# A change to a kernel

A Trainium2 kernel in raw Bass. Each change is traced through the code before it is run; then its result is given, and at the end why.

## The inputs

From the reference program:

~~~python
kernel_name = 'mk_prb_d2_jaxref_r4_d24a75'
~~~

The reference program's inputs, by name, type and shape:

~~~text
L0_attn_x: float32 [2, 2048, 256]
L0_attn_Wq: float32 [256, 256]
L0_attn_bq: float32 [256]
L0_attn_Wk: float32 [256, 256]
L0_attn_bk: float32 [256]
L0_attn_Wv: float32 [256, 256]
L0_attn_bv: float32 [256]
L0_attn_gamma: float32 [256]
L0_attn_beta: float32 [256]
L0_ffn_Wr: float32 [256, 8]
L0_ffn_br: float32 [8]
L0_ffn_W1: float32 [8, 256, 256]
L0_ffn_b1: float32 [8, 256]
L0_ffn_W2: float32 [8, 256, 256]
L0_ffn_b2: float32 [8, 256]
L1_attn_w_qkv: float32 [256, 768]
L1_attn_w_proj: float32 [256, 256]
L1_ffn_router_weight: float32 [16, 256]
L1_ffn_e_bias: float32 [16]
L1_ffn_gate_w: float32 [16, 128, 256]
L1_ffn_up_w: float32 [16, 128, 256]
L1_ffn_down_w: float32 [16, 256, 128]
L1_ffn_sh_gate_w: float32 [256, 256]
L1_ffn_sh_up_w: float32 [256, 256]
L1_ffn_sh_down_w: float32 [256, 256]
~~~

## The kernel

This version passes the check below. Parts that the changes do not touch are left out, as marked.

~~~python
from contextlib import ExitStack
import concourse.bass as bass
from concourse import mybir
P = 128
ALU = mybir.AluOpType
ACT = mybir.ActivationFunctionType
AX = mybir.AxisListType
F32 = mybir.dt.float32
BF16 = mybir.dt.bfloat16
I32 = mybir.dt.int32
U32 = mybir.dt.uint32
class Steps:
# ... lines 13 to 42 left out
def wait(eng, sem, value):
    if not (isinstance(value, int) and value <= 0):
        eng.wait_ge(sem, value)
# ... lines 46 to 50 left out
    for l, (acc, src, out) in each:
        lanes(l, tt, acc, src[:, :, 0:16], src[:, :, 16:32], ALU.add)
    for i in range(2, parts[0][1].shape[2] // 16):
        for l, (acc, src, out) in each:
            lanes(l, tt, acc, acc, src[:, :, 16 * i:16 * i + 16], ALU.add)
    for l, (acc, src, out) in each:
        lanes(l, tt, acc[:, :, 0:4], acc[:, :, 0:4], acc[:, :, 4:8], ALU.add)
    for l, (acc, src, out) in each:
        lanes(l, tt, acc[:, :, 8:12], acc[:, :, 8:12], acc[:, :, 12:16], ALU.add)
    for l, (acc, src, out) in each:
        lanes(l, tt, acc[:, :, 0:4], acc[:, :, 0:4], acc[:, :, 8:12], ALU.add)
    for l, (acc, src, out) in each:
        lanes(l, tt, acc[:, :, 4:6], acc[:, :, 0:4:2], acc[:, :, 1:4:2], ALU.add)
    for l, (acc, src, out) in each:
# ... lines 65 to 103 left out
def first_weights(nc, w, beta, C, E, ctx):
    K = C // P
    sb = lambda name, shape: ctx.enter_context(nc.sbuf_tensor(name, shape, F32))
# ... lines 107 to 112 left out
    def load(eng):
        eng.dma_start(wr[:], w["Wr"].rearrange("(k p) e -> p k e", p=P)).then_inc(w_in, 16)
        eng.dma_start(br[:], w["br"].unsqueeze(0)).then_inc(w_in, 16)
        for dst, name in ((wq, "Wq"), (wk, "Wk"), (wv, "Wv")):
            eng.dma_start(dst[:], w[name].rearrange("(k p) n -> p k n", p=P)).then_inc(w_in, 16)
        for dst, name in ((bq, "bq"), (bk, "bk")):
            eng.dma_start(dst[:], w[name].rearrange("(k p) -> p k", p=P),
                          allow_slow_non_contiguous=True).then_inc(w_in, 16)
        eng.dma_start(bv[:], w["bv"].unsqueeze(0).to_broadcast([P, C])).then_inc(w_in, 16)
        eng.dma_start(bt[:], beta.unsqueeze(0).to_broadcast([P, C])).then_inc(w_in, 16)
    return (wq, wk, wv, bq, bk, bv, bt, wr, br, w_in), load
def norm_and_project(nc, x_dram, xn_dram, mask_dram, kbias_dram, w, shared, load_ahead, x_space, qs_dram, ks_dram, vs_dram, ffn_dram, B, T, C, HEADS,
                     HV, ctx):
    sb = lambda name, shape, dt=F32: ctx.enter_context(nc.sbuf_tensor(name, shape, dt))
    ps = lambda name, shape, dt=F32: ctx.enter_context(nc.psum_tensor(name, shape, dt))
    sem = lambda name: nc.alloc_semaphore(name=name)
    K = C // P
    TT = 4
    CH = TT * P
    NT = B * T // P
    HT = NT // B
    N = B * T // CH
    NB = N // B
    D = C // HEADS
# ... lines 137 to 172 left out
    pq = ps("b_pq", [P, 2, CH])
# ... lines 174 to 199 left out
    with nc.Block() as block:
        @block.sync
        def _(sp):
# ... lines 203 to 209 left out
            def load_experts(b):
                sp.wait_ge(idx_ok, b + 1)
                for s in range(SLOTS):
# ... lines 213 to 218 left out
                    sp.dma_start(b2[:, n], w["b2"][bass.ds(e, 1)].to_broadcast([P, C])).then_inc(exp_in[b], 16)
            def store(c):
                b, u = divmod(c, NB)
                for i in range(4):
                    sp.wait_ge(parts_ok, c * 4 + (i + 1))
                    dst = (qs_dram, ks_dram)[i // 2]
# ... lines 225 to 232 left out
                    for to, src in rows:
                        sp.dma_start(to, src).then_inc(parts_out[i], 16)
# ... lines 235 to 250 left out
            HB = kbias_dram.shape[0] // B
            for b in range(B):
                dst = kbias_dram[b * HB:(b + 1) * HB].rearrange("h (t p) -> t h p", p=P)
                sp.dma_start(dst, kb[b * HT:(b + 1) * HT].unsqueeze(1).to_broadcast([HT, HB, P])).then_inc(stored, 16)
# ... lines 255 to 359 left out
        def _(act):
            def centre(b):
                act.wait_ge(mean_ok, b + 1)
                for t in range(b * HT, b * HT + HT):
                    nc.scalar.activation(c_[:, t, :], x[:, t, :], ACT.Identity, bias=st[:, NM, t:t + 1], scale=1.0).then_inc(centred, 1)
# ... lines 365 to 367 left out
            def quotient(t0):
                for t in (t0, t0 + 1):
                    act.wait_ge(root_ok, t // HT + 1)
                    wait(act, xn_ok, t - 3)
                    nc.scalar.activation(q0[:, t % 4, :], c_[:, t, :], ACT.Copy, scale=st[:, REC, t:t + 1]).then_inc(quot_ok, 1)
            def take_turned(n):
                act.wait_ge(t_ok, n + 1)
                for k in range(K):
                    nc.scalar.copy(xT[:, n % 2, k, :], pT[:, k, :]).then_inc(xT_ok, 1)
            def take(c):
                for i in range(4):
# ... lines 379 to 381 left out
                    nc.scalar.activation(qf[:, i, :], pq[:, i % 2, :], ACT.Relu, bias=bias,
                                         scale=0.25 if i < 2 else 1.0).then_inc(qf_ok, 1)
                    act.wait_ge(qf_ok, c * 4 + (i + 1))
                    wait(act, parts_out[i], c * 64)
                    nc.scalar.copy(parts[:, i, 0, :], qf[:, i, :]).then_inc(hi_ok, 1)
            def hidden(c):
                b = c // NB
                act.wait_ge(exp_in[b], 16 * 4 * SLOTS)
                for i in range(4):
# ... lines 391 to 395 left out
                    nc.scalar.copy(parts[:, i, 1, :], r[:, i, :]).then_inc(mid_ok, 1)
# ... lines 397 to 426 left out
        def _(dve):
# ... lines 428 to 487 left out
            def biased(c):
                wait(dve, va_ok, c * 2)
                for i in range(2):
                    dve.wait_ge(pv_ok, c * 4 + (i + 1))
                    tt(vb[:, i], pv[:, i], bv[:].unsqueeze(1).to_broadcast([P, 2, C]), ALU.add).then_inc(vb_ok, 1)
            def output(c):
# ... lines 494 to 500 left out
                for i in range(2):
                    dve.wait_ge(pv_ok, c * 4 + (2 + i + 1))
                    stt(fo[:, c % 2, 2 * i:2 * i + 2, :], pv[:, i], 0.5,
                        b2h[:, b:b + 1, :].to_broadcast([P, 2, C]), ALU.mult, ALU.add).then_inc(fo_ok, 1)
# ... lines 505 to 539 left out
def attention(nc, qs_dram, ks_dram, vs_dram, kbias_dram, mask_dram, att_dram, slots_dram, x_dram, xn_dram, ffn_dram, gamma, x1_dram,
              ahead_a, ahead_r, B, T, C, HEADS, HV, ctx):
    sb = lambda name, shape, dt=F32: ctx.enter_context(nc.sbuf_tensor(name, shape, dt))
    ps = lambda name, shape, dt=F32: ctx.enter_context(nc.psum_tensor(name, shape, dt))
    sem = lambda name: nc.alloc_semaphore(name=name)
    D = C // HEADS
# ... lines 546 to 549 left out
    KT = T // P
# ... lines 551 to 568 left out
    NG, N1 = len(groups), len(first)
# ... lines 570 to 574 left out
    width = [sum(p[2] for p in g[1]) + 64 for g in groups]
# ... lines 576 to 578 left out
    def plan():
# ... lines 580 to 644 left out
    TT, NCH, NQB = 4, KT // 4, NQ // B
# ... lines 646 to 648 left out
    mean, diff, var, root, one, scale = (sb(f"c_{n}", [P, KT]) for n in ("mean", "diff", "var", "root", "one", "scale"))
# ... lines 650 to 687 left out
    with nc.Block() as block:
        @block.sync
        def _(sp):
# ... lines 691 to 714 left out
            sp.dma_start(G[:], gamma.unsqueeze(0).to_broadcast([P, C])).then_inc(g_in, 16)
# ... lines 716 to 718 left out
            for kind, n, a, hh in steps:
# ... lines 720 to 723 left out
                elif kind == "values" and a == NG - 1 and n + 2 < NQ:
                    sp.wait_ge(values_ok, (n + 1) * NG)
# ... lines 726 to 731 left out
        def _(pool):
# ... lines 733 to 781 left out
            for n in range(NQ):
                pool.wait_ge(values_ok, (n + 1) * NG)
# ... lines 784 to 796 left out
        def _(pe):
# ... lines 798 to 811 left out
            for kind, n, a, hh in steps:
# ... lines 813 to 845 left out
                elif kind == "values":
# ... lines 847 to 851 left out
                    pe.wait_ge(exp_ok, (n * NG + a + 1) * HQ)
                    for kt, q0, qn, at in pieces:
                        for h in range(HQ):
                            mm = nc.tensor.matmul(po[HV * h:HV * h + HV, q0:q0 + qn], vh[:, s, kt, h, :],
                                                  prob[:, a % NP, h, at:at + qn], start=(kt == 0),
                                                  stop=(a in last and kt == pieces[-1][0]),
                                                  tile_position=(0, HV * h))
# ... lines 859 to 866 left out
        def _(act):
            for kind, n, g, hh in steps:
# ... lines 869 to 873 left out
                if hh == 0:
                    wait(act, values_ok, n * NG + g - (NP - 1))
                nc.scalar.activation(prob[:, g % NP, hh, 0:w], pst[:, u % NS, 0:w], ACT.Exp).then_inc(exp_ok, 1)
        @block.vector
        def _(dve):
# ... lines 879 to 885 left out
            def ahead_statistics(src, i):
                for t in (2 * i, 2 * i + 1):
                    ins = nc.vector.bn_stats(stats[:, t, :], src[:, t, :])
# ... lines 889 to 901 left out
            def ahead_scale():
# ... lines 903 to 907 left out
                step_a(nc.vector.reciprocal(scale[:], one[:]))
            def ahead_normalise(src, i):
                for t in (2 * i, 2 * i + 1):
                    ins = ts(A_[:, t, :], src[:, t, :], mean[:, t:t + 1], scale[:, t:t + 1], ALU.subtract, ALU.mult)
                if i == KT // 2 - 1:
                    step_a(ins)
            def ahead_residual(c, i):
                if i == 0:
                    if c == 0:
                        dve.wait_ge(g_in, 16)
                    step_a(tt(ahead_a[:, c], ahead_a[:, c], G[:].unsqueeze(1).to_broadcast([P, TT, C]), ALU.mult))
# ... lines 919 to 921 left out
            H = KT // 2
            def ahead(i):
# ... lines 924 to 927 left out
                elif i == H:
                    ahead_variance(1e-8)
                elif i == H + 1:
                    ahead_scale()
                elif i < 2 * H + 2:
                    ahead_normalise(A_, i - H - 2)
                elif i < 3 * H + 2:
                    ahead_residual(*divmod(i - 2 * H - 2, 2))
                elif i < 4 * H + 2:
                    ahead_statistics(R_, i - 3 * H - 2)
                elif i == 4 * H + 2:
                    ahead_variance(1e-5)
                elif i == 4 * H + 3:
# ... lines 941 to 943 left out
            LAST = max(j for j, s in enumerate(steps) if s[0] in ("first", "max", "rows"))
            tall = [2] * H + [6, 9] + [2] * H
            tall = tall + [4] * H + tall
            after = [j for j, s in enumerate(steps) if s[0] == "score" and j > LAST]
            due = {j: sum(tall) * (i + 1) / (len(after) - 10) for i, j in enumerate(after)}
            slices = used = 0
            for j, (kind, n, a, hh) in enumerate(steps):
# ... lines 951 to 956 left out
                if kind == "first":
# ... lines 958 to 967 left out
                    else:
                        nc.vector.tensor_reduce(mx[:, fh:fh + 2, qt, part], pf[:, slot, :, 0:kn], AX.X, ALU.max).then_inc(max_ok, 1)
                elif kind == "max":
                    of, base = slice(4 * a, 4 * a + 4), (n * NB + a) * 5
                    if hh == 0:
                        dve.wait_ge(max_ok, n * N1 + done_at[a] + 1)
                        nc.vector.tensor_reduce(nm[:, :, of], mx[:, :, of, :], AX.X, ALU.max).then_inc(chain, 1)
# ... lines 975 to 978 left out
                    elif hh == 2:
                        nc.vector.tensor_copy(msp[:, :, 0, :], nm[:, :, of]).then_inc(chain, 1)
                    elif hh == 3:
                        tt(nr[:, :, of], nm[:, :, of], msp[:, :, 0, :], ALU.subtract).then_inc(chain, 1)
                    elif hh == 4:
                        nc.vector.tensor_copy(msp[:, :, 1, :], nr[:, :, of]).then_inc(chain, 1)
                    elif hh == 5:
                        tt(msp[:, :, 2, :], nr[:, :, of], msp[:, :, 1, :], ALU.subtract).then_inc(split_ok, 1)
                elif kind == "rows":
# ... lines 988 to 990 left out
                elif kind == "take":
                    dve.wait_ge(values_ok, n * NG + (last[a] + 1))
                    wait(dve, turn_ok, n * NB + a)
                    nc.vector.tensor_copy(osb[:], po[:]).then_inc(take_ok, 1)
                elif kind == "turn":
# ... lines 996 to 1005 left out
                    dst = att[:, n % 2, a * 4:a * 4 + 4, :].rearrange("p t (h d) -> p t h d", d=D)
                    tt(dst, o[:, :, :, 0:D], rec[:].unsqueeze(3).to_broadcast([P, 4, HQ, D]), ALU.mult).then_inc(att_ok, 1)
            assert slices == len(tall) == 5 * H + 4
def join_and_project(nc, x_dram, xn_dram, att_dram, ffn_dram, gamma, x1_dram, rows_dram, turned_dram, wqkv, router_w, ahead, QT, KT,
                     V1, QL, KL, prob, spare, B, T, C, M, ctx):
    sb = lambda name, shape, dt=F32: ctx.enter_context(nc.sbuf_tensor(name, shape, dt))
    ps = lambda name, shape, dt=F32: ctx.enter_context(nc.psum_tensor(name, shape, dt))
    sem = lambda name: nc.alloc_semaphore(name=name)
    K, TT = C // P, 4
    CH = TT * P
# ... lines 1016 to 1035 left out
    pq = ps("e_pq", [P, 2, CH])
# ... lines 1037 to 1056 left out
    N = B * NCH
# ... lines 1058 to 1064 left out
    with nc.Block() as block:
        @block.sync
        def _(sp):
# ... lines 1068 to 1081 left out
            sp.dma_start(G[:], gamma.unsqueeze(0).to_broadcast([P, C])).then_inc(w_in, 16)
# ... lines 1083 to 1100 left out
        def _(act):
# ... lines 1102 to 1106 left out
            def normalise(i, src, dst, done):
                def body(m):
# ... lines 1109 to 1113 left out
                    for t in range(TT):
                        ins = nc.scalar.activation(dst[:, s, t, :], src[:, s, t, :], ACT.Identity, bias=nb[:, i, s, t:t + 1],
                                                   scale=nq[:, i, s, t:t + 1])
                    ins.then_inc(done, 1)
                return body
            def take(n):
# ... lines 1120 to 1123 left out
                nc.scalar.copy(xs[:, n % 2], pT[:]).then_inc(xs_ok, 1)
            def take_queries(n):
# ... lines 1126 to 1128 left out
                for i in range(2):
                    act.wait_ge(pq_ok, n * 4 + (i + 1))
                    nc.scalar.activation(QT[:, b * K + i, u * CH:(u + 1) * CH], pq[:, i, :], ACT.Copy,
                                         scale=0.25).then_inc(q_ok, 1)
                for i in range(2):
                    act.wait_ge(pq_ok, n * 4 + (2 + i + 1))
                    nc.scalar.copy(KT[:, b * K + i, u * CH:(u + 1) * CH], pq[:, i, :]).then_inc(k_ok, 1)
            def take_values(n):
                b, u = divmod(n, NCH)
                for i in range(2):
                    act.wait_ge(pv_ok, n * 2 + (i + 1))
                    dst = V1[:, b, :, u * TT + 2 * i:u * TT + 2 * i + 2, :].rearrange("p q t e -> p t q e")
                    nc.scalar.copy(dst, pv[:, i].rearrange("p t (q e) -> p t q e", q=NP)).then_inc(v_ok, 1)
# ... lines 1142 to 1155 left out
        def _(pe):
            pe.wait_ge(id_ok, 1)
            def turn(n):
                wait(pe, xs_ok, n)
                if n < NCH:
                    src = ahead[:, n]
                else:
                    pe.wait_ge(y1_ok, n - NCH + 1)
                    src = y1[:, n % 2]
                for k in range(K):
                    for t in range(TT):
                        mm = nc.tensor.transpose(pT[:, k, t * P:(t + 1) * P], src[:, t, k * P:(k + 1) * P], ident[:])
                mm.then_inc(turn_ok, 1)
            def products(n):
# ... lines 1170 to 1173 left out
                for i in range(4):
# ... lines 1175 to 1178 left out
                    for k in range(K):
                        mm = nc.tensor.matmul(pq[:, i % 2, :], w[:, k, i * P:(i + 1) * P], xs[:, s, k, :],
# ... lines 1181 to 1200 left out
            for i in range(2 * K):
                for k in range(K):
                    mm = nc.tensor.matmul(pq[:, 0, i * P:(i + 1) * P], w[:, k, i * P:(i + 1) * P], xl[:, k, :], start=(k == 0),
# ... lines 1204 to 1206 left out
        def _(dve):
# ... lines 1208 to 1210 left out
            def statistics(step, src, i, s, eps):
                for t in range(TT):
                    ins = nc.vector.bn_stats(stats[:, i, t, :], src[:, t, :])
# ... lines 1214 to 1245 left out
            def sum_up(m):
# ... lines 1247 to 1253 left out
                step(tt(o[:, s], o[:, s], G[:].unsqueeze(1).to_broadcast([P, TT, C]), ALU.mult))
# ... lines 1255 to 1262 left out
            def pool_rows(n):
                b, u = divmod(n, NCH)
                dve.wait_ge(xs_ok, n + 1)
                for k in range(K):
                    nc.vector.tensor_reduce(xl[:, k, b * M + u * (CH // L):b * M + (u + 1) * (CH // L)],
                                            xs[:, n % 2, k, :].rearrange("p (l n) -> p l n", n=L), AX.X, ALU.add).then_inc(ls_ok, 1)
            in_turn([(2, NCH, second_norm), (1, NCH, normed_attention), (0, NCH, attended), (1, N, pool_rows), (1, NCH, sum_up)])
            dve.wait_ge(lm_ok, 1)
            for i in range(2 * K):
                dst = (QL, KL)[i // K][:].rearrange("p (b k) m -> p k b m", k=K)[:, i % K]
                ts(dst, pq[:, 0, i * P:(i + 1) * P].rearrange("p (b m) -> p b m", m=M), (0.25, 1.0)[i // K], None,
                   ALU.mult).then_inc(lm_out, 1)
            dve.wait_ge(lm_out, 2 * K)
def landmarks_and_kernel3(nc, QL, KL, KS, KTb, Vb, VTb, qbd, KT, V1, tbd, second_e3t, e_bias, comb, rank, picked, ends, ahead, place, share, GR, TOPG, TOPK, SCALE, T, M, D, NPR, ctx):
    sb = lambda name, shape, dt=F32: ctx.enter_context(nc.sbuf_tensor(name, shape, dt))
    ps = lambda name, shape, dt=F32: ctx.enter_context(nc.psum_tensor(name, shape, dt))
# ... lines 1279 to 1294 left out
    pt = ps("t_pt", [P, 2, 4, P])
    pu = ps("t_pu", [P, P])
    pw = ps("t_pw", [P, 512])
    id0, id_ok, c_ok = sem("t_id0"), sem("t_id_ok"), sem("t_c_ok")
    chain_p = sem("t_chain_p")
    s3_ok, mx_ok, ex_ok, tr_ok, ta_ok, u_ok, uc_ok, w_ok, rs_ok, ts_ok, o_ok, mh_ok = (
        sem(f"t_{n}") for n in ("s3_ok", "mx_ok", "ex_ok", "tr_ok", "ta_ok", "u_ok", "uc_ok", "w_ok",
# ... lines 1302 to 1320 left out
    pairs_of = lambda i: pt[:, i].rearrange("p a b -> p (a b)")
# ... lines 1322 to 1327 left out
    d2 = sb("l_d2", [P, NPR, M])
    e2 = sb("l_e2", [P, NPR, M])
    kb = sb("l_kb", [P, NPR, P])
    mx, sm, cm = (sb(f"l_{n}", [P, NPR]) for n in ("mx", "sm", "cm"))
# ... lines 1332 to 1334 left out
    marks = pt[:].rearrange("p a b c -> p (a b c)").rearrange("p (n m) -> p n m", m=M)
    turned_marks = pt[:].rearrange("p a b c -> p (a b) c")
    HALF = NPR // 2
    DEPTH = 4
    with nc.Block() as block:
        @block.sync
        def _(sp):
            sp.dma_start(eb[:], e_bias.unsqueeze(0).to_broadcast([P, E])).then_inc(r_in, 16)
        @block.gpsimd
        def _(pool):
# ... lines 1345 to 1375 left out
            nc.gpsimd.tensor_tensor(VTb[:], e2[:], over(cm[:], M), ALU.mult)
            pool.wait_ge(kt_ok, 4)
            nc.gpsimd.tensor_tensor(Vb[:], KTb[:], over(cm[:], M), ALU.mult)
        @block.tensor
        def _(pe):
            def mark_products(n, bm, r):
                if n == 0:
                    pe.wait_ge(q_ok, BM)
                    pe.wait_ge(ks_ok, 1)
                    for a in range(NPR):
# ... lines 1386 to 1421 left out
            def turn(n, bm, r):
# ... lines 1423 to 1425 left out
                elif n == 1:
                    pe.wait_ge(cm_ok, 1)
                elif n in (2, 3):
                    pe.wait_ge(kt_ok, 2 * (n - 1))
                elif n == COUNT:
                    pe.wait_ge(taken, 1)
                turn_half(n, 0, r)
            def turn_half(n, half, r):
                wait(pe, ex_ok, n * 2 + (half + 1))
                for i in (2 * half, 2 * half + 1):
                    wait(pe, ta_ok, n * 4 + (i - 1))
                    for t in range(4):
                        k = i * 4 + t
                        mm = nc.tensor.transpose(pt[:, i % 2, t, :], e3[:, r % 2, k * P:(k + 1) * P], ident[:])
# ... lines 1440 to 1442 left out
            def values(n, bm, r):
                wait(pe, ta_ok, n * 4 + 4)
                wait(pe, uc_ok, n)
                for k in range(NT):
                    g = k % 4
                    mm = nc.tensor.matmul(pu[32 * g:32 * g + 32, :], V1[:, n, k, :], e3t[r % 2][k // (NT // 2)][:, k % (NT // 2), :], start=(k < 4),
                                          stop=(k >= NT - 4), tile_position=(0, 32 * g))
                mm.then_inc(u_ok, 1)
            def gather(n, bm, r):
# ... lines 1452 to 1455 left out
                nc.tensor.matmul(pw[:, 0:32], ttb[:], sel[:], start=True, stop=True).then_inc(w_ok, 1)
            staggered(pe, NPR, DEPTH, [(2, mark_sums), (2, mark_turn), (2, counts), (1, scores), (1, mark_products), (4, gather), (2, turn), (3, values), (2, turn_rest)], 4)
        @block.scalar
        def _(act):
            def take_turned(n, bm, r):
                wait(act, u_ok, n - 1)
                for i in (0, 1):
                    wait(act, tr_ok, n * 4 + (i + 1))
                    nc.scalar.copy(e3t[r % 2][0][:, i * 4:i * 4 + 4, :], pt[:, i % 2]).then_inc(ta_ok, 1)
            def take_rest(n, bm, r):
                for i in (2, 3):
                    wait(act, tr_ok, n * 4 + (i + 1))
                    nc.scalar.copy(e3t[r % 2][1][:, (i - 2) * 4:(i - 2) * 4 + 4, :], pt[:, i % 2]).then_inc(ta_ok, 1)
# ... lines 1469 to 1480 left out
            def place_marks(n, bm, r):
                if n == 1:
                    act.wait_ge(k2_ok, 1)
                    act.wait_ge(ones_ok, 1)
                    nc.scalar.copy(kb[0:M, :, 0:M], e2[0:M]).then_inc(bd_ok, 1)
                    nc.scalar.copy(kb[M:P, :, M:P], e2[M:P]).then_inc(bd_ok, 1)
            def take_marks(n, bm, r):
                if n in (2, 3):
                    act.wait_ge(lt_ok, n - 1)
                    part = slice((n - 2) * HALF, (n - 1) * HALF)
                    nc.scalar.copy(KTb[0:M, part], turned_marks[0:M, :, 0:M]).then_inc(kt_ok, 1)
                    nc.scalar.copy(KTb[M:P, part], turned_marks[M:P, :, M:P]).then_inc(kt_ok, 1)
            staggered(act, NPR, DEPTH, [(2, take_marks), (2, take_turned), (1, exp), (1, exp_marks), (1, place_marks), (2, take_rest)], 4)
        @block.vector
        def _(dve):
# ... lines 1496 to 1500 left out
            for bm in range(BM):
                tt(qbd[:, bm * 4:bm * 4 + 4, :].rearrange("p a (b m) -> p (a b) m", m=M),
                   qs[:, bm:bm + 1, :].to_broadcast([P, H8, M]), over(hm[:], M), ALU.mult).then_inc(q_ok, 1)
# ... lines 1504 to 1510 left out
            def group_scores():
                dve.wait_ge(r_in, 16)
                both(tt, sc[:], comb[:], eb[:].unsqueeze(1).to_broadcast([P, NR, E]), ALU.add)
                pairs = [(i, j) for i in range(EG) for j in range(i + 1, EG)]
                best = [tmp[:, l, :, 0:GR] for l in range(2)]
                for n, (i, j) in enumerate(pairs):
# ... lines 1517 to 1525 left out
            def count(val, n, items):
                for i0 in items:
                    for after in (True, False):
                        part = []
                        for l, i in enumerate((i0, i0 + 1)):
# ... lines 1531 to 1533 left out
                        for l, i, cols in part:
                            me = val[:, :, i:i + 1].to_broadcast([P, NR, cols.stop - cols.start])
# ... lines 1536 to 1541 left out
            def choose_groups():
# ... lines 1543 to 1545 left out
                both(tt, groups, groups, rank[:, 1, :, 0:GR].unsqueeze(3).to_broadcast([P, NR, GR, EG]), ALU.mult)
# ... lines 1547 to 1551 left out
            def weights():
                both(tt, comb[:], comb[:], rank[:, 1], ALU.mult)
                both(nc.vector.tensor_reduce, s1[:], comb[:], AX.X, ALU.add)
# ... lines 1555 to 1575 left out
            def count_tiles():
                both(tt, total[:], until[:, :, NR - 1:NR].to_broadcast([P, E, NR]),
                     steps_[:].unsqueeze(1).to_broadcast([P, E, NR]), ALU.is_gt)
                both(nc.vector.tensor_reduce, full[:], total[:], AX.X, ALU.add)
# ... lines 1580 to 1583 left out
            def of_choice(dst, val, k):
                both(nc.vector.scalar_tensor_tensor, by[:], rank[:, 0], float(k), val, ALU.is_equal, ALU.mult)
                both(nc.vector.tensor_reduce, dst, by[:], AX.X, ALU.add)
# ... lines 1587 to 1589 left out
            def route(n, bm, r):
                if n == 0:
                    group_scores()
                elif n == 1:
                    choose_groups()
                elif n < 2 + E // 2:
                    count(sc[:], E, [2 * (n - 2)])
                elif n == 2 + E // 2:
                    pick()
                elif n == 3 + E // 2:
                    weights()
                elif n == COUNT:
                    count_ahead()
                elif n == COUNT + 1:
                    count_tiles()
                elif n == COUNT + 2:
                    find_places(0)
                elif n == COUNT + 3:
                    of_choice(share[:, 0], comb[:], 0)
                    lanes.join(0)
            def shift_marks(n, bm, r):
                if n == 0:
                    dve.wait_ge(s2_ok, 1)
                    mark_step(nc.vector.tensor_reduce(mx[:], marks, AX.X, ALU.max))
                    tt(d2[:], marks, over(mx[:], M), ALU.subtract).then_inc(d_ok, 1)
            def normalise_marks(n, bm, r):
                if n == 0:
                    dve.wait_ge(e_ok, 1)
                    mark_step(nc.vector.tensor_reduce(sm[:], e2[:], AX.X, ALU.add))
                    mark_step(nc.vector.reciprocal(sm[:], sm[:]))
                    tt(e2[:], e2[:], over(sm[:], M), ALU.mult).then_inc(k2_ok, 1)
                elif n == 1:
                    dve.wait_ge(cs_ok, 1)
                    mark_step(nc.vector.tensor_reduce(cm[:], marks, AX.X, ALU.max))
                    nc.vector.reciprocal(cm[:], cm[:]).then_inc(cm_ok, 1)
            def maximum(n, bm, r):
                s = r % 2
                for h in range(2):
                    wait(dve, s3_ok, n * 2 + (h + 1))
                    nc.vector.tensor_reduce(nmh[:, s, h:h + 1], p3[:, h * HT:(h + 1) * HT], AX.X, ALU.max,
# ... lines 1630 to 1633 left out
            def take_values(n, bm, r):
                wait(dve, u_ok, n + 1)
                wait(dve, w_ok, n)
                nc.vector.tensor_copy(ttb[:], pu[:]).then_inc(uc_ok, 1)
            def divide(n, bm, r):
# ... lines 1639 to 1646 left out
                wait(dve, w_ok, n + 1)
                nc.vector.tensor_scalar(tsc[:], pw[:, 0:32], rs[:, s:s + 1], None, ALU.mult).then_inc(ts_ok, 1)
                wait(dve, ts_ok, n + 1)
                dst = tbd[:, bass.ds(n, 1), :][:, 0]
                nc.vector.tensor_tensor(dst.rearrange("p (h d) -> p h d", h=2), tsc[:].rearrange("p (h d) -> p h d", h=2),
                                        over(bmask[:], 16), ALU.mult).then_inc(o_ok, 1)
            staggered(dve, NPR, DEPTH, [(2, take_counts), (2, normalise_marks), (1, maximum), (1, shift_marks), (4, divide), (3, take_values), (2, route)], 4)
def scatter(nc, dst, index, src):
    return nc.gpsimd.indirect_dma_start(out=dst, out_offset=bass.IndirectOffsetOnAxis(ap=index.bitcast(U32), axis=0), in_=src,
                                        in_offset=None)
def inverse(nc, KTb, Vb, VTb, tbd, W, comb, rank, ends, ahead, place, share, owner, rows_dram, xrows, slots_dram, early, TOPK, NPR, ITERS,
            ctx):
    sb = lambda name, shape, dt=F32: ctx.enter_context(nc.sbuf_tensor(name, shape, dt))
    ps = lambda name, shape, dt=F32: ctx.enter_context(nc.psum_tensor(name, shape, dt))
# ... lines 1661 to 1668 stand in the diff
    NT = owner.shape[1]
    C = xrows.shape[2] - 16
    chain = sem("r_chain2")
    tiles_i = sb("r_tiles_i", [1, NT], I32)
    tiles_f = sb("r_tiles_f", [1, NT])
    by = sb("r_by2", [P, NR, E])
    placef = sb("r_placef2", [P, NR])
    before = sb("r_before", [1, NT, E])
    ownerf = sb("r_ownerf", [1, NT])
    consts, share_ok, tag_ok, sent = (sem(f"r_{n}") for n in ("consts2", "share_ok", "tag_ok", "sent"))
# ... lines 1679 to 1684 stand in the diff
    with nc.Block() as block:
        @block.sync
        def _(sp):
            for i, part in enumerate((slice(0, NR // 4), slice(NR // 4, NR))):
                sp.dma_start(xrows[:, part, 0:C], rows_dram.rearrange("(n p) c -> p n c", p=P)[:, part]).then_inc(rows_in[i], 16)
        @block.gpsimd
        def _(pool):
            nc.gpsimd.memset(eye[:], 0.0).then_inc(id0, 1)
            for h in range(2):
                pool.wait_ge(id0, h + 1)
# ... lines 1695 to 1701 stand in the diff
            nc.gpsimd.tensor_copy(tiles_f[:], tiles_i[:]).then_inc(consts, 1)
            nc.gpsimd.memset(xrows[:, :, C:], 0.0).then_inc(tag_ok, 1)
            pool.wait_ge(tag_ok, 1)
            for k in range(-(-early // NR)):
                if k:
                    pool.wait_ge(sent, 16 * k * NR)
                nc.gpsimd.iota(xrows[:].bitcast(I32)[:, :, C:C + 1], pattern=[[P * TOPK, NR], [1, 1]], base=k,
                               channel_multiplier=TOPK).then_inc(tag_ok, 1)
                wait(pool, share_ok, k)
                nc.gpsimd.tensor_copy(xrows[:, :, C + 1:C + 2], share[:, k].unsqueeze(2)).then_inc(tag_ok, 1)
                pool.wait_ge(tag_ok, 2 * k + 3)
                for t in range(min(NR, early - k * NR)):
                    if k == 0 and t in (0, NR // 4):
                        pool.wait_ge(rows_in[t // (NR // 4)], 16)
                    scatter(nc, slots_dram, place[:, k, t:t + 1], xrows[:, t, :]).then_inc(sent, 16)
# ... lines 1717 to 1762 stand in the diff
            lanes = Lanes(dve, chain, 2)
            tt, ts = nc.vector.tensor_tensor, nc.vector.tensor_scalar
            def both(operation, *operands):
                lanes.join(1)
                lanes(0, operation, *operands)
                lanes.last[1] = lanes.last[0]
            def of_choice(dst, val, k):
                both(nc.vector.scalar_tensor_tensor, by[:], rank[:, 0], float(k), val, ALU.is_equal, ALU.mult)
                both(nc.vector.tensor_reduce, dst, by[:], AX.X, ALU.add)
            def find_place_and_share(k):
                of_choice(placef[:], ahead[:].rearrange("p e t -> p t e"), k)
                both(nc.vector.tensor_copy, place[:, k], placef[:])
                of_choice(share[:, k], comb[:], k)
                lanes.join(0)
                dve.sem_inc(share_ok, 1)
            def compare_owners():
                dve.wait_ge(consts, 1)
                both(tt, before[:], ends[0:1, :].unsqueeze(1).to_broadcast([1, NT, E]), over(tiles_f[:], E), ALU.is_le)
            def find_owners():
                both(nc.vector.tensor_reduce, ownerf[:], before[:], AX.X, ALU.add)
# ... lines 1783 to 1803 stand in the diff
    sem = lambda name: nc.alloc_semaphore(name=name)
    assert B == 2
    K = C // P
    H8, H = P // D, C // D
    NT = T // P
    N, DEPTH = B * NT, 8
    hm = sb("k_hm", [P, H8])
    kbd = sb("k_kbd", [P, B * K, H8, M])
    ident = sb("k_ident", [P, P])
    wp = sb("k_wp", [P, K, C])
    d = sb("k_d", [P, 2, H, M])
    e = sb("k_e", [P, 2, H, M])
# ... lines 1816 to 1821 left out
    pt = ps("k_pt", [P, H // 2, P])
# ... lines 1823 to 1827 left out
    TOPK, NR = place.shape[1], place.shape[2]
# ... lines 1829 to 1832 left out
    with nc.Block() as block:
# ... lines 1834 to 1868 left out
        def _(pe):
# ... lines 1870 to 1872 left out
            def scores(n, u, s):
                wait(pe, d_ok, n - 1)
                for k in range(K):
                    for g in range(2):
                        half = slice(g * P // 2, (g + 1) * P // 2)
                        mm = nc.tensor.matmul(p1[:, s, g * H8 + k * H8 // 2:g * H8 + (k + 1) * H8 // 2, :],
                                              QT[half, s * K + k, u * P:(u + 1) * P],
                                              kbd[half, s * K + k, g * H8 // 2:(g + 1) * H8 // 2, :],
                                              start=True, stop=True, tile_position=(g * P // 2, 0))
                mm.then_inc(s_ok, 1)
            def turn(n, u, s):
                wait(pe, n_ok, n + 1)
                wait(pe, ta_ok, n)
                for i in range(H // 2):
                    mm = nc.tensor.transpose(pt[:, i, :], en[:, s, 2 * i:2 * i + 2, :].rearrange("p h m -> p (h m)"), ident[:])
                mm.then_inc(t_ok, 1)
            def values(n, u, s):
                wait(pe, ta_ok, n + 1)
                wait(pe, va_ok, n)
                for k in range(K):
                    for g in range(4):
                        mm = nc.tensor.matmul(pv[32 * g:32 * g + 32, k, :], W[:, s * (H // 2) + k * 4 + g, :],
                                              et[:, s, g // 2 * 4 + k * 2 + g % 2, :],
                                              start=True, stop=True, tile_position=(0, 32 * g))
# ... lines 1897 to 1905 left out
        def _(act):
            def take_turned(n, u, s):
                wait(act, t_ok, n + 1)
                wait(act, v_ok, n - 1)
                nc.scalar.copy(et[:, s], pt[:]).then_inc(ta_ok, 1)
# ... lines 1911 to 1914 left out
            def take_values(n, u, s):
                wait(act, v_ok, n + 1)
                wait(act, o_ok, n - 1)
                nc.scalar.copy(svt[:, s], pv[:]).then_inc(va_ok, 1)
            staggered(act, N, DEPTH, [(5, take_turned), (2, exp), (5, take_values)])
        @block.vector
        def _(dve):
            dve.wait_ge(hm_ok, 1)
            for bk in range(B * K):
                ins = nc.vector.tensor_tensor(kbd[:, bk], KS[:, bk:bk + 1, :].to_broadcast([P, H8, M]), over(hm[:], M), ALU.mult)
            ins.then_inc(kbd_ok, 1)
            def shift(n, u, s):
                wait(dve, s_ok, n + 1)
                nc.vector.tensor_reduce(mx[:, s], p1[:, s], AX.X, ALU.max).then_inc(max_ok, 1)
# ... lines 1929 to 1931 left out
            def sums(n, u, s):
                wait(dve, e_ok, n + 1)
                nc.vector.tensor_reduce(sm[:, s], e[:, s], AX.X, ALU.add).then_inc(sum_ok, 1)
# ... lines 1935 to 1945 left out
    sb = lambda name, shape: ctx.enter_context(nc.sbuf_tensor(name, shape, F32))
# ... lines 1947 to 1956 left out
def experts(nc, turned_dram, gu, d, w_in, owner, y4_space, x2, slots_dram, parts_dram, out_dram, N, C, I, E, NSH,
            TOPK, ctx):
    sb = lambda name, shape, dt=F32: ctx.enter_context(nc.sbuf_tensor(name, shape, dt))
    sem = lambda name: nc.alloc_semaphore(name=name)
    K, CH, TT = C // P, 512, 4
# ... lines 1962 to 1979 left out
    ps = ctx.enter_context(nc.psum_tensor("x_ps", [P, 8, CH], F32))
    pg = ps[:, 0:4].rearrange("p (s i) n -> p s i n", i=2)
    py = ps[:, 4:8].rearrange("p (s b) (t c) -> p s (b t) c", s=2, c=C)
# ... lines 1983 to 1998 left out
    TH = TT // 2
# ... lines 2000 to 2005 left out
    with nc.Block() as block:
        @block.sync
        def _(sp):
# ... lines 2009 to 2017 left out
            for c in range(NCH):
                src = parts_dram[0:N * TOPK].rearrange("(n p k) c -> p n (k c)", p=P, k=TOPK)
                if c >= 2:
                    sp.wait_ge(summed, TOPK * (c - 1))
                sp.dma_start(y4[:, c % 2], src[:, c * TT:(c + 1) * TT, :]).then_inc(y4_in[c % 2], 16)
# ... lines 2023 to 2107 left out
        def _(act):
            for n in range(NU + 1):
                if n < NU:
# ... lines 2111 to 2113 left out
                    nc.scalar.copy(xs[:, n % 2], pT[:, n % 2]).then_inc(xs_ok, 1)
# ... lines 2115 to 2120 left out
            def store(c):
                for h in range(2) if c == NCH - 1 else (None,):
                    act.wait_ge(o_ok, 2 * c + (2 if h is None else h + 1))
                    t0, t1 = (c * TT, (c + 1) * TT) if h is None else (c * TT + h * TH, c * TT + (h + 1) * TH)
                    for k in range(K):
                        act.dma_start(tiled(out_dram)[:, t0:t1, k * P:(k + 1) * P], result(c, h)[:, :, k, :]).then_inc(out_ok, 16)
# ... lines 2127 to 2138 left out
        def _(dve):
            tt = nc.vector.tensor_tensor
            for n in range(1, NU + 3):
# ... lines 2142 to 2154 left out
                if 0 <= m < NU:
# ... lines 2156 to 2159 left out
                    tt(yr[:, m % YB], pyr[:, m % 2], tags[:, 2 * m:2 * m + 2, 1:2].to_broadcast([P, 2, C]), ALU.mult).then_inc(yr_ok, 1)
# ... lines 2161 to 2187 left out
def two_layers(nc, x, Wq, bq, Wk, bk, Wv, bv, gamma, beta, Wr, br, W1, b1, W2, b2, w_qkv, w_proj, router_wT, e_bias,
               gate_w, up_w, down_w, sh_gate_w, sh_up_w, sh_down_w, out):
    B, T, C = x.shape
    N = B * T
    HEADS, HV = 16, 32
    DA = C // HEADS
    NQ = B * HEADS // 4
    NPR = B * HEADS // 2
    M, ITERS = 64, 6
    E, GROUPS, TOP_GROUPS, TOP_K, SCALE = 16, 4, 2, 4, 2.5
    I = gate_w.shape[2]
# ... lines 2199 to 2218 left out
    with ExitStack() as kept:
# ... lines 2220 to 2230 left out
        with nc.cleanup_on_exit():
            with ExitStack() as layer:
# ... lines 2233 to 2236 left out
                with ExitStack() as lm:
                    sb = lambda name, shape: lm.enter_context(nc.sbuf_tensor(name, shape, F32))
                    KS = sb("KS", [P, B * C // P, M])
                    W = sb("W", [P, NPR, 32])
                    xrows = sb("x_rows", [P, N // P, XW])
                    KT = xrows[:].rearrange("p n c -> p (n c)")[:, 0:B * C // P * T].rearrange("p (a t) -> p a t", t=T)
                    with ExitStack() as k23:
                        s2 = lambda name, shape: k23.enter_context(nc.sbuf_tensor(name, shape, F32))
# ... lines 2245 to 2249 left out
                        tbd = s2("tbd", [P, NPR, 32])
                        k2T, inv, invT = (s2(n, [P, NPR, P]) for n in ("k2T", "inv", "invT"))
                        unused = [a[:].rearrange("p n c -> p (n c)")[:, NPR * M:].rearrange("p (t c) -> p t c", c=P) for a in (k2T, inv)]
                        stacked = [a[:].rearrange("p n c -> p (n c)")[:, 0:NPR * M].rearrange("p (n m) -> p n m", m=M) for a in (k2T, inv, invT)]
                        with ExitStack() as kv:
                            s3 = lambda name, shape: kv.enter_context(nc.sbuf_tensor(name, shape, F32))
                            V1 = s3("V1", [P, B, NPR // B, T // P, 32])
                            QL, KL = (s3(n, [P, B * C // P, M]) for n in ("QL", "KL"))
                            qbd = s3("qbd", [P, NPR, P])
# ... lines 2259 to 2261 left out
                            with ExitStack() as c:
                                landmarks_and_kernel3(nc, QL, KL, KS, *stacked, qbd, KT, V1[:].rearrange("p b q t e -> p (b q) t e"), tbd, unused, e_bias, comb, rank, picked, ends, slots_ahead, place, share, GROUPS,
                                        TOP_GROUPS, TOP_K, SCALE, T, M, DA, NPR, c)
                        with ExitStack() as c:
                            inverse(nc, *stacked, tbd, W, comb, rank, ends, slots_ahead, place, share, owner, rows_dram, xrows, slots, EARLY, TOP_K, NPR, ITERS, c)
                    gu, d, w_in, load = expert_weights(nc, gate_w, up_w, down_w, sh_gate_w, sh_up_w, sh_down_w, C, I, E, NSH, lm)
                    with ExitStack() as c:
                        kernel1(nc, QT, KS, W, w_proj, x1, load, place, share, xrows, slots, EARLY, B, T, C, M, DA, c)
# ... lines 2270 to 2282 left out
    I = a['L1_ffn_gate_w'].shape[1]
# ... lines 2284 to 2300 left out
~~~

## The check

Each version is built for the chip and then run in the instruction-level simulator with its race detector on. The run must end, and the outputs must be finite and agree with the reference within bounds. A version can fail by a data race, a semaphore race, a deadlock, NaN or inf, wrong values, a read of memory that it has not written, or a refusal by the build. The simulator fills memory that was never written with NaN and refuses most reads of bytes that still belong to an earlier tile.

## Change 1, to the kernel above

~~~diff
--- before.py
+++ after.py
@@ -1661,8 +1661,10 @@
     sem = lambda name: nc.alloc_semaphore(name=name)
     NG, M = NPR // 4, VTb.shape[2]
     two = [slice(h * M, (h + 1) * M) for h in range(2)]
-    At, X = (sb(f"i_{n}", [P, NPR, M]) for n in ("At", "X"))
-    B3 = sb("i_B3", [P, NPR, M])
+    AQ = sb("i_AQ", [P, NPR, 2, M])
+    X = sb("i_X", [P, NPR, M])
+    t0, t1 = (sb(f"i_t{i}", [P, NPR, 32]) for i in range(2))
+    LAST = ITERS - 1
     eye = sb("i_eye", [P, M])
     eyes = sb("i_eyes", [P, 3, M])
     NR, E = comb.shape[1], comb.shape[2]
@@ -1679,6 +1681,8 @@
     chain_p = sem("r_chain_p")
     pm = ps("i_pm", [P, 2 * NG, 4 * P])
     pq = pm[:, :, 0:4 * M].rearrange("p b (k m) -> p b k m", m=M)
+    pw = pm[:, :, 0:4 * 2 * M].rearrange("p b (k m) -> p b k m", m=2 * M)
+    pt = pm[:, :, 0:4 * 32].rearrange("p b (k m) -> p b k m", m=32)
     id0, eye_ok, mm_ok, dv_ok, ac_ok, w_ok = (
         sem(f"i_{n}") for n in ("id0", "eye_ok", "mm_ok", "dv_ok", "ac_ok", "w_ok"))
     rows_in = [sem(f"r_rows_in{i}") for i in range(2)]
@@ -1695,7 +1699,7 @@
                 nc.gpsimd.affine_select(out=eye[:], in_=eye[:], compare_op=ALU.not_equal, fill=1.0, base=-h * M,
                                         pattern=[[-1, M]], channel_multiplier=1).then_inc(id0, 1)
             pool.wait_ge(id0, 3)
-            for i, v in enumerate((7.0, 15.0, 13.0)):
+            for i, v in enumerate((7.0, 15.0, 3.25)):
                 nc.gpsimd.tensor_scalar(eyes[:, i, :], eye[:], v, None, ALU.mult).then_inc(eye_ok, 1)
             step = Steps(pool, chain_p)
             step(nc.gpsimd.iota(tiles_i[:], pattern=[[1, NT]], base=0, channel_multiplier=0))
@@ -1717,46 +1721,62 @@
             pool.wait_ge(sent, 16 * early)
         @block.tensor
         def _(pe):
-            def iteration(it):
-                plan = ((KTb, Vb), (Vb, KTb), (At, X), (At, X), (VTb, B3), (B3, VTb))
-                for i, (lhs, rhs) in enumerate(plan):
-                    for g in range(NG):
-                        dv = {0: 0, 1: 0, 2: 1, 3: 2, 4: 3, 5: 3}[i]
-                        ac = {0: 0, 1: 0, 2: 1, 3: 1, 4: 1, 5: 1}[i]
-                        if dv == 0:
-                            wait(pe, dv_ok, it * (3 * NG))
-                            wait(pe, ac_ok, it * (3 * NG))
-                        else:
-                            pe.wait_ge(dv_ok, it * (3 * NG) + ((dv - 1) * NG + g + 1))
-                            pe.wait_ge(ac_ok, it * (3 * NG) + ((ac - 1) * NG + g + 1))
-                        if i == 5:
-                            pe.wait_ge(dv_ok, it * (3 * NG) + (2 * NG + g + 1))
-                        for k in range(4):
-                            n = g * 4 + k
-                            for h in two:
-                                mm = nc.tensor.matmul(pq[h, (i % 2) * NG + g, k, :], lhs[h, n, :], rhs[h, n, :],
-                                                      start=True, stop=True, tile_position=(h.start, h.start))
-                        mm.then_inc(mm_ok, 1)
+            def product(s, out, width, lhs, rhs, g):
+                for k in range(4):
+                    n = g * 4 + k
+                    for h in two:
+                        mm = nc.tensor.matmul(out[h, s % 2 * NG + g, k, 0:width], lhs(h, n), rhs(h, n), start=True, stop=True,
+                                              tile_position=(h.start, h.start))
+                mm.then_inc(mm_ok, 1)
+            A = lambda h, n: AQ[h, n, 0, :]
+            Q = lambda h, n: AQ[h, n, 1, :]
+            both_AQ = lambda h, n: AQ[h, n].rearrange("p a m -> p (a m)")
+            x = lambda h, n: X[h, n, :]
+            for g in range(NG):
+                product(0, pq, M, lambda h, n: KTb[h, n, :], lambda h, n: Vb[h, n, :], g)
             for it in range(ITERS):
-                iteration(it)
-            pe.wait_ge(ac_ok, ITERS * 3 * NG)
-            pe.wait_ge(dv_ok, ITERS * 3 * NG)
-            for n in range(NPR):
-                for h in two:
-                    mm = nc.tensor.matmul(pm[h, 0, n * 32:(n + 1) * 32], VTb[h, n, :], tbd[h, n, :], start=True, stop=True,
-                                          tile_position=(h.start, h.start))
-            mm.then_inc(w_ok, 1)
+                s = 1 + 3 * it
+                for g in range(NG):
+                    pe.wait_ge(ac_ok, it * NG + g + 1)
+                    pe.wait_ge(dv_ok, (3 * it) * NG + g + 1)
+                    product(s, pq, M, A, x, g)
+                for g in range(NG):
+                    pe.wait_ge(dv_ok, (3 * it + 1) * NG + g + 1)
+                    product(s + 1, pq, M, A, x, g)
+                for g in range(NG):
+                    pe.wait_ge(dv_ok, (3 * it + 2) * NG + g + 1)
+                    if it == 0:
+                        product(s + 2, pq, M, Q, A, g)
+                    elif it < LAST:
+                        product(s + 2, pw, 2 * M, x, both_AQ, g)
+                    else:
+                        product(s + 2, pt, 32, x, lambda h, n: tbd[h, n, :], g)
+            for g in range(NG):
+                pe.wait_ge(ac_ok, ITERS * NG + g + 1)
+                product(s + 3, pt, 32, Q, lambda h, n: t0[h, n, :], g)
+            for g in range(NG):
+                pe.wait_ge(dv_ok, (3 * LAST + 3) * NG + g + 1)
+                product(s + 4, pt, 32, lambda h, n: VTb[h, n, :], lambda h, n: t1[h, n, :], g)
         @block.scalar
         def _(act):
+            quad = lambda a, g: a[:, g * 4:g * 4 + 4, :]
+            for g in range(NG):
+                act.wait_ge(mm_ok, g + 1)
+                nc.scalar.copy(AQ[:, g * 4:g * 4 + 4, 0, :], pq[:, g]).then_inc(ac_ok, 1)
             for it in range(ITERS):
-                for i, dst, scale in ((1, At, 1.0), (4, Vb, 0.25), (5, VTb, 0.25)):
-                    for g in range(NG):
-                        act.wait_ge(mm_ok, it * (6 * NG) + (i * NG + g + 1))
-                        nc.scalar.activation(dst[:, g * 4:g * 4 + 4, :], pq[:, (i % 2) * NG + g], ACT.Copy,
-                                             scale=scale).then_inc(ac_ok, 1)
-            act.wait_ge(w_ok, 1)
-            nc.scalar.copy(W[:].rearrange("p n e -> p (n e)"), pm[:, 0]).then_inc(ac_ok, 1)
-            act.wait_ge(ac_ok, ITERS * 3 * NG + 1)
+                s = 3 + 3 * it
+                for g in range(NG):
+                    act.wait_ge(mm_ok, s * NG + g + 1)
+                    if it == 0:
+                        nc.scalar.copy(AQ[:, g * 4:g * 4 + 4, 0, :], pq[:, s % 2 * NG + g]).then_inc(ac_ok, 1)
+                    elif it < LAST:
+                        nc.scalar.copy(quad(AQ[:].rearrange("p n a m -> p n (a m)"), g), pw[:, s % 2 * NG + g]).then_inc(ac_ok, 1)
+                    else:
+                        nc.scalar.copy(quad(t0, g), pt[:, s % 2 * NG + g]).then_inc(ac_ok, 1)
+            for g in range(NG):
+                act.wait_ge(mm_ok, (s + 2) * NG + g + 1)
+                nc.scalar.copy(quad(W, g), pt[:, (s + 2) % 2 * NG + g]).then_inc(ac_ok, 1)
+            act.wait_ge(ac_ok, (ITERS + 2) * NG)
         @block.vector
         def _(dve):
             dve.wait_ge(eye_ok, 3)
@@ -1783,21 +1803,28 @@
                 both(ts, ownerf[:], ownerf[:], float(E - 1), None, ALU.min)
                 both(nc.vector.tensor_copy, owner[:], ownerf[:])
                 lanes.join(0)
-            def polynomial(it, i, dst, e):
+            def polynomial(s, src, dst, e, scale):
                 for g in range(NG):
-                    dve.wait_ge(mm_ok, it * (6 * NG) + (i * NG + g + 1))
-                    nc.vector.scalar_tensor_tensor(dst[:, g * 4:g * 4 + 4, :], pq[:, (i % 2) * NG + g], -1.0,
+                    dve.wait_ge(mm_ok, s * NG + g + 1)
+                    nc.vector.scalar_tensor_tensor(dst[:, g * 4:g * 4 + 4, :], src[:, s % 2 * NG + g, :, 0:M], scale,
                                                    eyes[:, e:e + 1, :].to_broadcast([P, 4, M]), ALU.mult,
                                                    ALU.add).then_inc(dv_ok, 1)
+            polynomial(0, pq, X, 0, -1.0)
             for it in range(ITERS):
-                for i, dst, e in ((0, X, 0), (2, X, 1), (3, B3, 2)):
-                    polynomial(it, i, dst, e)
+                s = 1 + 3 * it
+                polynomial(s, pq, X, 1, -1.0)
+                polynomial(s + 1, pq, AQ[:, :, 1, :] if it == 0 else X, 2, -0.25)
+                if it < LAST:
+                    polynomial(s + 2, pw if it else pq, X, 0, -1.0)
                 if it + 1 < TOPK:
                     find_place_and_share(it + 1)
                 elif it + 1 == TOPK:
                     compare_owners()
                 elif it == TOPK:
                     find_owners()
+            for g in range(NG):
+                dve.wait_ge(mm_ok, (s + 3) * NG + g + 1)
+                nc.vector.tensor_copy(t1[:, g * 4:g * 4 + 4, :], pt[:, (s + 3) % 2 * NG + g]).then_inc(dv_ok, 1)
 def kernel1(nc, QT, KS, W, wproj, x1_dram, load_ahead, place, share, xrows, slots_dram, early, B, T, C, M, D, ctx):
     sb = lambda name, shape, dt=F32: ctx.enter_context(nc.sbuf_tensor(name, shape, dt))
     ps = lambda name, shape, dt=F32: ctx.enter_context(nc.psum_tensor(name, shape, dt))
~~~

### Trace

1. Hunks, in order.
 - Buffers: `At`, `B3` give way to `AQ` [P, NPR, 2, M], `X`, `t0`, `t1` [P, NPR, 32]; `LAST = ITERS - 1`.
 - PSUM: views `pw` (4 × 128 columns) and `pt` (4 × 32) added over `pm`, beside `pq` (4 × 64).
 - Pool: third eye constant 13.0 becomes 3.25.
 - PE: six products per iteration become three, plus one before and two after; waits on `ac_ok` and `dv_ok` renumbered; `w_ok` unused.
 - ACT: copies of A, of A and Q together, of `t0`, and of `W`.
 - DVE: `polynomial(s, src, dst, e, scale)`, and a `t1` copy at the end.

2. Shapes. NPR = 2·16/2 = 16, M = 64, NG = 4, ITERS = 6, LAST = 5. `pm` is [P, 8, 512] fp32, so each index of dim 1 is one 2 KiB bank. Product s, group g goes to bank `s % 2 * NG + g`. The widest output, `pw`, ends at column 512 of its bank, and one matmul writes 128 columns. `AQ[h, n].rearrange("p a m -> p (a m)")` is 128 contiguous elements, matching width 2M. `quad(W, g)` is [P, 4, 32], like `pt[:, bank]`. W pair n now comes from g = n // 4, k = n % 4, the same slot as the old n·32 columns. PE reads only SBUF; ACT and DVE read PSUM and write fp32 to SBUF, and each DVE polynomial has one PSUM input. All legal.

3. Algebra: does each product transpose correctly? A matmul gives lhsT.T @ rhs. Product 0 gives KTb.T·Vb = K·V = A. Then `product(s, pq, M, A, x, g)` gives A.T·X, whereas the old code kept `At` so as to get A·X. The question is whether A is symmetric. The printed lines have `Vb` = `KTb`·`cm` and `VTb` = `e2`·`cm`. `VTb` must be the transpose of `Vb` for the old plan, so cm takes one value per matrix. It is the reciprocal of the max along the row of `marks`. Hence V0 = c·K.T and A0 = c·K·K.T, symmetric up to rounding. Every later A, X and Q is a polynomial in A0, so they are symmetric and commute. The transposes are harmless.

4. Recurrence. Old: V' = 0.25·V·(13 − A(15 − A(7 − A))). New: X = 7 − A, X = 15 − A·X, X = 3.25 − 0.25·A·X, which is the same factor q. Since V' = V·q, A' = K·V' = A·q.
 - it = 0: q goes to `AQ[:, :, 1, :]`, and product 3 is Q.T·A = A'.
 - it = 1 to 4: x.T·[A | Q] = [A' | cumulative Q]. The next X comes from columns 0:M of `pw`, the A' half.
 - it = 5: x.T·tbd = q5·tbd, into `t0`. Then Q.T·t0 is `t1`, and VTb.T·t1 = V0·(q0…q4)·q5·tbd = `W`.

 The result is mathematically equal to the old one.

5. Rounding: does losing the recomputed K·V amplify errors? On directions with tiny eigenvalue, q is about 3.25, so six rounds grow an fp32 error near 1e-7 by about 1200, to around 1e-4. Near eigenvalue 1, take a small antisymmetric error N. Following A.T·X gives 6 − 7N, then X = 9 + 7N, then 9 − 2N, then X = 1 + 0.5N, and A' = 1 + 0.5N: it shrinks. Between eigenvalues 1 and 0 the growth is 1 to 1.5. Moderate drift only; the bound of the check is not printed.

6. Count of `mm_ok`. Product s group g makes it s·4 + g + 1. PE order is s = 0; it = 0: 1, 2, 3; it = 1: 4, 5, 6; …; it = 5: 16, 17, 18; then 19 and 20. ACT uses s = 3 + 3·it, giving 3, 6, …, 18, and after the loop s + 2 = 20, even, banks 0–3, which matches product 20. DVE uses s = 1 + 3·it, ending at 16; `s + 3` = 19, banks 4–7. They match.

7. Count of `dv_ok`. Polynomial on product j leaves j·4 + g + 1 for j = 0 to 17; at it = 5 the third is skipped, and the `t1` copy is index 18. PE waits index 3·it before product s (X of A), 3·it + 1 before s + 1, and 3·it + 2 before s + 2. At it = 5 these are 15, 16 and 17. `(3 * LAST + 3) * NG + g + 1` = 73 + g is the `t1` copy. Place finding increments other semaphores. Closed.

8. Count of `ac_ok`. First copies give 1–4, iteration it gives 4(it+1) + g + 1, and W gives 29–32. PE waits it·4 + g + 1 before using A, and `ITERS * NG + g + 1` = 25 + g for `t0`. The last wait is (6 + 2)·4 = 32. All reachable, and no wait depends on work behind it: ACT and DVE each wait only on earlier products.

9. PSUM reuse.
 - Product 2 overwrites bank g, read by ACT (ac g+1) and DVE (dv g+1); PE waited for both before product 1.
 - Product 3 overwrites bank 4+g, read by DVE index 1, awaited before product 2.
 - Product 5 overwrites product 3's bank, with two readers; before product 4, PE waits ac 5+g and dv 13+g.
 - Middle trip, it = 3, s = 10: the readers of product 9 are met before 10 by ac 13+g and dv 37+g, and 11 may overwrite.
 - End: 18 over 16 (dv index 16 awaited before 17); 19 over 17 (index 17 before 18); 20 over 18 (ac 25+g before 19).

 Closed.

10. SBUF reuse. X group g is rewritten only after `mm_ok` of the product that read it: product s, then s + 1, then s + 2. At it = 0, X skips one rewrite; its last reader is product 2, and polynomial(3) waits for product 3, later on the in-order PE. ACT rewrites `AQ` group g after `mm_ok` of s + 2, whose predecessors read A. `Q` first comes from DVE index 2 and is read by product 3 after that wait; the ACT copy over it at it = 1 follows product 6. Cumulative Q from it = 4 (ac 21+g) is awaited before product 16, so product 19 is safe. `t0` and `t1` are written before read. `tbd`, `VTb`, `KTb` and `Vb` are filled by the previous block and no longer overwritten.

11. Both readers on one bank. ACT `nc.scalar.copy(AQ[...,0,:], pq[:, g])` and DVE `polynomial(0, pq, X, 0, -1.0)` both wait only for `mm_ok` ≥ g + 1 and read bank g. Nothing orders them. The same happens at products 3, 6, …, 15. The old plan gave each product one reading engine. The Trainium skill's PSUM page says ScalarE and VectorE on one bank and quadrant at once raise `PSUM_COLLISION`, reads against reads included, and may return wrong data on silicon. No line of the change orders the pair. The check here is the simulator with its race detector; two reads leave the bytes unchanged under any order. Whether it counts such a pair as a bank conflict is not shown. This stays an open risk.

12. Space. Old: 3 × 4096 = 12,288 bytes per partition. New: 8192 + 4096 + 2 × 2048 = 16,384, 4096 more. The `kv` stack with `V1` and `qbd` (8192) closes before `inverse`, so its space is free here. The growth should fit.

13. Pool: `eyes` still gives three `eye_ok` increments and DVE waits for 3. ACT uses copies only. Iterations keep the `find_place_and_share` conditions, so `share_ok` counts hold.

14. Weighing. Counts, reuse and algebra close. The riskiest new access is the simultaneous ACT and DVE read of one bank; values are safe in simulation since PE reuses that bank only after `pe.wait_ge(ac_ok, it * NG + g + 1)` and the matching `dv_ok` wait. If that pair is reported, the failure is a bank conflict, B; rounding is a smaller risk. The forecast is a pass.

Verdict before the run: it passes the check (chance of passing: 72 in 100).

### Result

The version failed with a data race.

~~~text
PsumBankConflict: PSUM bank conflict (core 0): DVE READ(i_pm) and the earlier Activation READ(i_pm) both use PSUM bank 0, partitions 0-31, and nothing orders them: the earlier instruction is Activation instruction #1587 and engine DVE is only synchronized with Activation instructions through #1586.
Prior Instruction I-19428 : ACT TensorCopy wait:S[i_mm_ok]>=1 out=[dt.float32@i_AQ_set:[[2048, 128], [128, 4], [1, 64]]] in=[dt.float32@i_pm_set:[[4096, 128], [1, 256]]]  update:S[i_ac_ok]++1
Current Instruction I-19496 : DVE TensorScalarPtr wait:S[i_mm_ok]>=1 out=[dt.float32@i_X_set:[[1024, 128], [1, 256]]] in=[dt.float32@i_pm_set:[[4096, 128], [1, 256]], -1, dt.float32@i_eyes_set:[[192, 128], [0, 4], [1, 64]]] op0=AluOpType.mult reverse0=False op1=AluOpType.add reverse1=False apply_transpose=False is_tensor_scalar_addr=False is_scalar_tensor_tensor=True is_tensor_tensor_scan=False negate_second_output=False  update:S[i_dv_ok]++1
~~~

## Trying a fix

Step 11 found the pair: the copy of Activation instruction #1587 and DVE's `polynomial(0, pq, X, 0, -1.0)` read bank 0, both after only `i_mm_ok` >= 1. The two reads need an order; an `ac_ok` wait inside `polynomial` covers products 0, 3, …, 15 alike.

~~~diff
--- before.py
+++ after.py
@@ -1807,4 +1807,6 @@
                 for g in range(NG):
                     dve.wait_ge(mm_ok, s * NG + g + 1)
+                    if s % 3 == 0:
+                        dve.wait_ge(ac_ok, s // 3 * NG + g + 1)
                     nc.vector.scalar_tensor_tensor(dst[:, g * 4:g * 4 + 4, :], src[:, s % 2 * NG + g, :, 0:M], scale,
                                                    eyes[:, e:e + 1, :].to_broadcast([P, 4, M]), ALU.mult,
~~~

For shared product 3j, group g, ACT's copy brings `ac_ok` to 4j + g + 1, exactly the new wait, so DVE reads afterwards. ACT waits only for PE, and PE reaches each such product on earlier DVE counts, so no cycle forms. Later ACT increments follow the counted ones. The other products have one reader. The remaining risk is rounding in the coupled recurrence, which the first fault may have hidden; a pass is likely. Chance of passing: 86 in 100.

The patched version passed the check.

The run confirms that the ordered version ends without a report and that the coupled recurrence stays within the bounds; the patched version was not run on a chip. The patch cures the fault: at products 0, 3, …, 15, DVE reads each bank after ACT has copied it. It gives up only the overlap of those two reads of a group; the merged products and the new recurrence stay.

## Why change 1 failed

The rule is on the Trainium skill's PSUM page: no two of TensorE, ScalarE and VectorE may access one bank and 32-partition quadrant at once, reads against reads included. Before the change each product had one reading engine, so that reader's wait on `mm_ok` was enough, with PE's waits on `ac_ok` and `dv_ok` before it reused a bank.

A chip would be exposed to harm too: the page measured ScalarE-read with VectorE-read on one bank and quadrant as `PSUM_COLLISION`, with wrong data for the colliding readers. This kernel on a chip: not run.

The trace in hindsight. Step 11 found the exact pair, wrote "Nothing orders them" and cited the right rule. It then set the pair aside because "two reads leave the bytes unchanged under any order", and left open whether the check counts it. That argument fits a byte race, while a bank collision concerns simultaneous access. With `mm_ok` the only semaphore on both sides, the unordered pair was certain from the printed lines. The check's text does not name a PSUM bank conflict; the run shows that it counts one and reports it as a data race.

Step 14 rested its forecast of a pass on the same argument, that values are "safe in simulation" through `pe.wait_ge(ac_ok, it * NG + g + 1)`. That wait protects the bytes from PE, but it holds only PE back and does not order the ACT read against the DVE read of the same product. Step 14 did name the right failure in case the pair was reported.

Step 5 expected moderate rounding drift, and step 14 called it a smaller risk. The patched version keeps the same recurrence and passed the check, so that drift stays within the bound there. In step 3, the sentence that `cm` takes one value per matrix was inferred from the old plan.

To carry over. When two of TensorE, ScalarE and VectorE use one PSUM bank and quadrant, look for an order between their accesses, direct or through another engine, even if both only read or use different columns. Two readers that share only a wait on the matmul's semaphore are not ordered by it.
